# A change to a kernel

A Trainium2 kernel in raw Bass. Each change is traced through the code before it is run; then its result is given, and at the end why.

## The inputs

From the reference program:

~~~python
kernel_name = 'mk_adj_resnorm_d4_adj_256_80f1c6'
~~~

The reference program's inputs, by name, type and shape:

~~~text
x: float32 [128, 64, 256]
adj: float32 [64, 64]
L0_gnn_Wc: float32 [256, 256]
L0_gnn_bc: float32 [256]
L0_gnn_g1: float32 [256]
L0_gnn_be1: float32 [256]
L0_gnn_Wq: float32 [256, 256]
L0_gnn_Wk: float32 [256, 256]
L0_gnn_Wv: float32 [256, 256]
L0_gnn_Wo: float32 [256, 256]
L0_gnn_bo: float32 [256]
L0_gnn_g2: float32 [256]
L0_gnn_be2: float32 [256]
L0_gnn_W1: float32 [256, 512]
L0_gnn_b1: float32 [512]
L0_gnn_W2: float32 [512, 256]
L0_gnn_b2: float32 [256]
L0_gnn_g3: float32 [256]
L0_gnn_be3: float32 [256]
L1_gnn_Wg0: float32 [256, 256]
L1_gnn_bg0: float32 [256]
L1_gnn_Wg1: float32 [256, 256]
L1_gnn_bg1: float32 [256]
L1_gnn_Wih: float32 [4, 1024, 256]
L1_gnn_Whh: float32 [4, 1024, 256]
L1_gnn_bih: float32 [4, 1024]
L1_gnn_bhh: float32 [4, 1024]
L2_gnn_W1: float32 [512, 256]
L2_gnn_b1: float32 [512]
L2_gnn_g1: float32 [512]
L2_gnn_be1: float32 [512]
L2_gnn_W2: float32 [256, 512]
L2_gnn_b2: float32 [256]
L2_gnn_g2: float32 [256]
L2_gnn_be2: float32 [256]
L3_gnn_Wq: float32 [256, 128]
L3_gnn_bq: float32 [128]
L3_gnn_Wk: float32 [256, 128]
L3_gnn_bk: float32 [128]
L3_gnn_Wv: float32 [256, 128]
L3_gnn_bv: float32 [128]
L3_gnn_Wo: float32 [128, 256]
L3_gnn_bo: float32 [256]
L3_gnn_alpha: float32 []
L3_gnn_gamma: float32 []
~~~

## The kernel

This version passes the check below. Parts that the changes do not touch are left out, as marked.

~~~python
from contextlib import ExitStack
import concourse.bass as bass
from concourse import mybir
ALU = mybir.AluOpType
ACT = mybir.ActivationFunctionType
F32 = mybir.dt.float32
F32R = mybir.dt.float32r
AX_X = mybir.AxisListType.X
P = 128
BATCH, NODES, D = 128, 64, 256
TOKENS = BATCH * NODES
KD = D // P
HEADS = 4
HEAD_DIM = D // HEADS
HID0 = 2 * D
HID2 = 2 * D
ATT3 = 128
MAX_SKIP = 4
GATES = 4
EPS = 1e-5
NEG = 1e9
OTHER_GRAPH = 4e9
SQUARINGS = 24
RUN = 3
GROUP = 256
STREAMS = 4
TILES = GROUP // P
TURNS = TOKENS // GROUP // STREAMS
BANKS = 8 // STREAMS
HALF = BANKS // 2
def alone(eng, waits_passed):
    eng.sem_inc(waits_passed, 1)
def ahead(eng, *lists, by=1):
    for group in lists:
        for s in group:
            eng.sem_inc(s, by)
class Chain:
    def __init__(self, eng, sem, per_turn=0):
        self.eng, self.sem, self.per_turn = eng, sem, per_turn
        self.base, self.n = 0, 0
    def turn(self, i):
        assert self.n in (0, self.per_turn), (self.n, self.per_turn)
        self.base, self.n = i * self.per_turn, 0
    def at(self, i, n):
        self.base, self.n = i * self.per_turn, n
    def step(self, ins):
        ins.then_inc(self.sem, 1)
        self.n += 1
    def settle(self):
        self.eng.wait_ge(self.sem, self.base + self.n)
    def end(self):
        assert self.n == self.per_turn, (self.n, self.per_turn)
def weave(eng, turns, plan, part, stage):
    period, lead = plan["period"], plan["lead"]
    late = max(tick for p in ("pe", "act", "dve", "pool", "sp") for tick in plan.get(p, {}).values()) // period
    def round_of(i):
        for at in range(period):
            for s in range(STREAMS):
                for slot, tick in plan[part].items():
                    if tick % period == (at + lead[s]) % period:
                        turn = i + ((at + lead[s]) // period - tick // period)
                        if not isinstance(turn, int) or 0 <= turn < turns:
                            stage(s, slot, turn)
    for i in range(-1, late):
        round_of(i)
    with eng.Fori(late, turns - 1) as i:
        round_of(i)
    for i in range(turns - 1, turns + late):
        round_of(i)
def build_stack(nc, t, out):
    with ExitStack() as ctx:
        build_program(nc, ctx, t, out.rearrange("b n d -> (b n) d"))
def build_program(nc, ctx, t, out_rows):
    def sb(name, shape):
        return ctx.enter_context(nc.sbuf_tensor(name, shape, F32))
    def sem(name):
        return ctx.enter_context(nc.semaphore(name))
    phase_sems = []
    def psem(name):
        phase_sems.append(nc.alloc_semaphore(name))
        return phase_sems[-1]
    def sems(name, n=STREAMS):
        return [psem(f"{name}{s}") for s in range(n)]
    def end_phase():
        nc.clear_and_free_semaphores(list(phase_sems))
        phase_sems.clear()
        nc.all_engine_barrier()
    H = sb("H", [P, KD, BATCH, NODES])
    Hflat = H[:].rearrange("p k b n -> p k (b n)")
    R_WORDS, ARENA = 12288, 6400
    R = ctx.enter_context(nc.sbuf_tensor("R", [P, R_WORDS], F32R))
    arena = sb("arena", [P, ARENA])
    ps = ctx.enter_context(nc.psum_tensor("ps", [P, 8, 512], F32))
    state_rows = [nc.dram_tensor(f"residual{n}", (TOKENS, D), F32).ap() for n in range(2)]
# ... lines 95 to 98 left out
    mask0 = ctx.enter_context(nc.sbuf_tensor("mask0", [P, NODES], F32R))
    bias3 = ctx.enter_context(nc.sbuf_tensor("bias3", [P, 2, P], F32R))
    ident_r = ctx.enter_context(nc.sbuf_tensor("ident_r", [P, P], F32R))
# ... lines 102 to 105 left out
    b1_col = sb("b1_col", [P, HID0 // P])
    MB = HID2 // P
# ... lines 108 to 119 left out
    SETS = 2 * STREAMS
# ... lines 121 to 126 left out
    NJ = 2 * TILES
# ... lines 128 to 130 left out
    STATE_WORDS = KD * TOKENS
    upper = ExitStack()
    H2 = upper.enter_context(nc.sbuf_tensor("H2", [P, KD, BATCH, NODES], F32))
    def region(*pieces):
        at = [0] * len(pieces)
        def take(*dims):
            n = 1
            for x in dims:
                n *= x
            for q, base in enumerate(pieces):
                if at[q] + n <= base.shape[1]:
                    v = base[:, at[q]:at[q] + n]
                    at[q] += n
                    if len(dims) == 2:
                        v = v.rearrange("p (a b) -> p a b", a=dims[0])
                    if len(dims) == 3:
                        v = v.rearrange("p (a b c) -> p a b c", a=dims[0], b=dims[1])
                    if len(dims) == 4:
                        v = v.rearrange("p (a b c d) -> p a b c d", a=dims[0], b=dims[1], c=dims[2])
                    return v
            raise AssertionError((dims, at))
        return take
# ... lines 153 to 159 left out
    W2 = w0(HID0 // P, D)
# ... lines 161 to 163 left out
    Wq_r, Wk_r, Wv_r = (w0r(2, KD, D) for _ in range(3))
    W1_r = w0r(2, KD, HID0)
# ... lines 166 to 178 left out
    def tiles_of(v):
        return v.rearrange("p (t d) -> p t d", t=TILES)
    def blocks_of(v):
        return v.rearrange("p (k n) -> p k n", k=KD)
    def half(s, h):
        b = BANKS * s + HALF * h
        return ps[:, b:b + HALF, :].rearrange("p b w -> p (b w)")
    def token_major(s, h, width=D):
        return half(s, h)[:, 0:TILES * width].rearrange("p (t d) -> p t d", t=TILES)
    def feature_major(s, h):
        return blocks_of(half(s, h))
    def squares(s):
        return ps[:, BANKS * s:BANKS * (s + 1), :].rearrange("p b (c n) -> p (b c) n", n=P)
    def mixed_by_graph(s):
        return ps[:, BANKS * s:BANKS * (s + 1), 0:KD * P].rearrange("p g (c i) -> p g c i", i=NODES)
    def graph_order(v):
        return v.rearrange("p k (n g i) -> p g (k n) i", n=TILES, g=2)
    def part_of(h):
        return slice(NODES * h, NODES * (h + 1))
    def mix_by_graph(pe, s, src, weights):
        alone(pe, waits_passed)
        for k in range(KD):
            for n in range(TILES):
                for c in range(2):
                    for g in range(2):
                        f = k * P + NODES * c
                        mm = pe.matmul(mixed_by_graph(s)[part_of(c), g, TILES * k + n, :],
                                       src[part_of(g), n, f:f + NODES], weights[part_of(g), part_of(g)],
                                       start=True, stop=True)
        return mm
    PIECES = 4
    def add_in_pieces(pool, out, in0, in1):
        words = TILES * D // PIECES
        per_tile = D // words
        for piece in range(PIECES):
            n, f = piece // per_tile, piece % per_tile * words
            ins = pool.tensor_tensor(out[:, n, f:f + words], in0[:, n, f:f + words], in1[:, n, f:f + words], ALU.add)
        return ins
    def over_tiles(v, width=D):
        return v.unsqueeze(1).to_broadcast([P, TILES, width])
    def group_rows(dram):
        return dram.rearrange("(g t p) d -> g p t d", p=P, t=TILES)
    def rows_of_group(view, s, turn):
        return view[bass.ds(turn * STREAMS + s, 1)].rearrange("g p t d -> (g p) t d")
    def columns_of(state, s, turn):
        return state[:, :, bass.ds((turn * STREAMS + s) * GROUP, GROUP)]
    x_rows, out_view = group_rows(t["x"]), group_rows(out_rows)
    state0, state1 = (group_rows(v) for v in state_rows)
    S = range(STREAMS)
    def raw(v):
        return v.bitcast(F32)
    PASSES = ((0, 0), (1, 0), (0, 1))
    def exact_mm(pe, out, lhsT, rhs, start, stop):
        for n, (a, b) in enumerate(PASSES):
            mm = pe.matmul(out, lhsT(a), rhs(b), start=start and n == 0, stop=stop and n == len(PASSES) - 1)
        return mm
# ... lines 235 to 241 left out
    def rows(name):
        return t[name].partition_broadcast(P)
    LN_STATS = 2 * TILES - 1
    def ln_statistics(dve, c, y, s, ready):
        for n in range(TILES):
            c.step(dve.bn_stats(ln_stats[:, s, n, :], y[:, n, :]))
        c.settle()
        alone(dve, waits_passed)
        for n in range(TILES):
            ins = dve.bn_aggr(ln_mv[:, s, n, :], ln_stats[:, s, n, :])
            if n < TILES - 1:
                c.step(ins)
        ins.then_inc(ready, 1)
    def ln_reciprocal(pool, c, s, ready, rstd, count):
        pool.wait_ge(ready, count)
        c.step(pool.tensor_tensor(ln_veps[:, s, :], ln_mv[:, s, :, 1], eps_tile[:, 0:TILES], ALU.add))
        c.settle()
        pool.tensor_tensor(ln_rstd[:, s, :], ln_veps[:, s, :], minus_half[:, 0:TILES], ALU.pow).then_inc(rstd, 1)
    LN_SHIFT = 3
    def ln_reciprocal_and_shift(pool, c, s, ready, rstd, count):
        pool.wait_ge(ready, count)
        c.step(pool.tensor_tensor(ln_veps[:, s, :], ln_mv[:, s, :, 1], eps_tile[:, 0:TILES], ALU.add))
        c.step(pool.tensor_tensor(ln_shift[:, s, :], zeros[:], ln_mv[:, s, :, 0], ALU.subtract))
        c.settle()
        c.step(pool.tensor_tensor(ln_rstd[:, s, :], ln_veps[:, s, :], minus_half[:, 0:TILES], ALU.pow))
        c.settle()
        pool.tensor_tensor(ln_shift[:, s, :], ln_shift[:, s, :], ln_rstd[:, s, :], ALU.mult).then_inc(rstd, 1)
    def ln_apply(act, y, s, rstd, count):
        act.wait_ge(rstd, count)
        for n in range(TILES):
            ins = act.activation(y[:, n, :], y[:, n, :], ACT.Identity, bias=ln_shift[:, s, n:n + 1],
                                 scale=ln_rstd[:, s, n:n + 1])
        return ins
    LN_AFFINE = 2 * TILES
    def ln_affine(dve, c, y, s, g, be, ready, rstd, count, ready_count=None):
        dve.wait_ge(ready, count if ready_count is None else ready_count)
        for n in range(TILES):
            c.step(dve.scalar_tensor_tensor(out=y[:, n, :], in0=y[:, n, :], scalar=ln_mv[:, s, n, 0:1], in1=g,
# ... lines 280 to 289 left out
        def __init__(self, eng, name, per_slot):
            self.per_slot = per_slot
            total = sum(per_slot.values())
            self.chains = [Chain(eng, x, total) for x in sems(name)]
        def enter(self, s, slot, turn):
            c = self.chains[s]
            c.at(turn, sum(n for k, n in self.per_slot.items() if k < slot))
            return c
        def leave(self, s, slot):
            c = self.chains[s]
            want = sum(n for k, n in self.per_slot.items() if k <= slot)
            assert c.n == want, (slot, c.n, want)
# ... lines 302 to 313 left out
    def ps0(b):
        return ps[:, b, :]
# ... lines 316 to 336 left out
    def first(turn):
        return isinstance(turn, int) and turn == 0
# ... lines 339 to 345 left out
    fm = [w0r(2, KD, GROUP) for _ in S]
    flat_at = [buf(HEADS * TILES * P) for _ in S]
    attnT = [v[:, 0:HEADS * P].rearrange("p (h q) -> p h q", h=HEADS) for v in flat_at]
    qkT = [v.rearrange("p (q k n) -> p q k n", q=2, k=KD) for v in flat_at]
    mT = [v.rearrange("p (m n) -> p m n", m=HID0 // P) for v in flat_at]
    def score_blocks(s):
        return ps[:, BANKS * s:BANKS * (s + 1), 0:NJ * NODES].rearrange("p b (c k) -> p b c k", k=NODES)
    def mixed_rows(s):
        return ps[:, BANKS * s:BANKS * (s + 1), 0:KD * P].rearrange("p n (k q) -> p n k q", k=KD)
    def by_graph(v):
        return v.rearrange("p k (g n i) -> p k n g i", g=2, n=TILES)
    def graph_rows(g):
        return slice(NODES * g, NODES * (g + 1))
    def up_ps(s):
        return ps[:, BANKS * s:BANKS * (s + 1), :].rearrange("p b w -> p (b w)").rearrange(
            "p (m n) -> p m n", m=HID0 // P)
    (xr0_loaded, mixed, mixed_ready, product_done, turned, fm_hi, fm_ready,
     var_ready, rstd_ready, x_ready, biased_ready, qkv_done, qkv_ready, sc_done, sc_ready, exp_ready, at_ready,
     atT_ready, up_done, gelu_ready, var2_ready, rstd2_ready, y_made, yx_ready, y_ready, y_stored) = (sems(n) for n in
# ... lines 365 to 369 left out
    FM = 2
# ... lines 371 to 377 left out
    with nc.Block() as block:
        @block.sync
        def _(sp):
# ... lines 381 to 406 left out
            def stage(s, slot, turn):
                if slot == 2 and not (isinstance(turn, int) and turn == TURNS - 1):
                    sp.wait_ge(x_ready[s], 2 * turn + 1)
                    sp.dma_start(xs_t[s], rows_of_group(x_rows, s, turn + 1)).then_inc(xs_loaded[s], 16)
                if slot == 4:
                    sp.wait_ge(yx_ready[s], turn + 1)
                    sp.dma_start(xr0_t[s], rows_of_group(x_rows, s, turn)).then_inc(xr0_loaded[s], 16)
                if slot == 18:
                    sp.wait_ge(y_ready[s], turn + 1)
                    sp.dma_start(rows_of_group(state0, s, turn), y_t[s]).then_inc(y_stored[s], 16)
# ... lines 417 to 419 left out
            for s in S:
                sp.wait_ge(product_done[s], 3 * TURNS)
            sp.dma_start(wstage[0], t["wih"][0]).then_inc(stage_loaded[0], 16)
        @block.gpsimd
        def _(pool):
# ... lines 425 to 435 left out
            c = Chain(pool, pool_steps)
            def link(ins):
                c.step(ins)
                c.settle()
# ... lines 440 to 457 left out
            link(pool.tensor_scalar(ddinv, ident[:], col[:, 5:6], None, ALU.mult))
            pool.tensor_scalar(big, ident[:], col[:, 0:1], None, ALU.mult).then_inc(spread_asked, 1)
            link(pool.tensor_scalar(parent_gamma[:], col[:, 0:1], 0.0, scal[:, 1:2], ALU.is_gt, ALU.mult))
            link(pool.tensor_scalar(rest_gamma[:], parent_gamma[:], -1.0, 1.0, ALU.mult, ALU.add))
# ... lines 462 to 496 left out
                    pool.wait_ge(y_stored[s], 16 * turn + 16)
                    add_in_pieces(pool, x2b_t[s], hb_t[s], over_tiles(b2)).then_inc(biased_ready[s], 1)
                if slot == 16:
                    pool.wait_ge(y_made[s], turn + 1)
                    pool.wait_ge(xr0_loaded[s], 16 * turn + 16)
                    add_in_pieces(pool, y_t[s], y_t[s], xr0_t[s]).then_inc(yx_ready[s], 1)
            weave(pool, TURNS, plan0, "pool", stage)
        @block.scalar
        def _(act):
            act.wait_ge(w0_loaded, 16 * 16)
            for split, w in splits0:
                act.activation(split[:, 0], w, ACT.Copy).then_inc(w0_hi, 1)
            act.wait_ge(small_loaded, 8 * 16)
            def stage(s, slot, turn):
                if slot == 0:
                    act.wait_ge(mixed[s], 2 * turn + 1)
                    act.activation(graph_order(zT_f[s]), mixed_by_graph(s), ACT.Copy).then_inc(mixed_ready[s], 1)
                if slot == 3:
                    act.wait_ge(turned[s], 3 * turn + 1)
                    act.activation(fm[s][:, 0], feature_major(s, 0), ACT.Copy).then_inc(fm_hi[s], 1)
                if slot == 4:
                    act.wait_ge(qkv_done[s], 2 * turn + 1)
                    act.activation(qkT[s][:, 0], feature_major(s, 0), ACT.Copy, scale=float(HEAD_DIM) ** -0.5)
                    act.activation(qkT[s][:, 1], feature_major(s, 1), ACT.Copy).then_inc(qkv_ready[s], 1)
                if slot == 5:
                    act.wait_ge(qkv_done[s], 2 * turn + 2)
                    act.activation(v_t[s], token_major(s, 0), ACT.Copy).then_inc(qkv_ready[s], 1)
                if slot == 7:
                    act.wait_ge(sc_ready[s], turn + 1)
                    for j in range(2 * NJ):
                        ins = act.activation(attn[s][:, j, :], score_blocks(s)[:, j // NJ, j % NJ, :], ACT.Exp,
                                             bias=sm_max[:, s, j:j + 1])
                    ins.then_inc(exp_ready[s], 1)
                if slot == 9:
                    act.wait_ge(turned[s], 3 * turn + 2)
                    act.activation(attnT[s], squares(s)[:, 0:HEADS, :], ACT.Copy).then_inc(atT_ready[s], 1)
                if slot == 10:
                    act.wait_ge(mixed[s], 2 * turn + 2)
                    act.activation(zT_f[s].rearrange("p k (n q) -> p n k q", n=TILES), mixed_rows(s),
                                   ACT.Copy).then_inc(mixed_ready[s], 1)
                if slot == 13:
                    act.wait_ge(turned[s], 3 * turn + 3)
                    act.activation(fm[s][:, 0], feature_major(s, 1), ACT.Copy).then_inc(fm_hi[s], 1)
                if slot == 14:
                    act.wait_ge(up_done[s], turn + 1)
                    for m in range(HID0 // P):
                        ins = act.activation(mT[s][:, m, :], up_ps(s)[:, m, :], ACT.Gelu, bias=b1_col[:, m:m + 1])
                    ins.then_inc(gelu_ready[s], 1)
                if slot == 18:
                    ln_apply(act, y_t[s], STREAMS + s, rstd2_ready[s], 2 * turn + 2).then_inc(y_ready[s], 1)
            weave(act, TURNS, plan0, "act", stage)
        @block.vector
        def _(dve):
            small = Chain(dve, small_steps)
            def link(ins):
                small.step(ins)
                small.settle()
            def sums(part):
                if part == 1:
                    dve.wait_ge(sums_asked, 1)
                    link(dve.tensor_reduce(col[:, 1:2], abd, AX_X, ALU.add))
                    link(dve.tensor_reduce(col[:, 2:3], abdT, AX_X, ALU.add))
                if part == 2:
                    link(dve.tensor_reduce(col[:, 3:4], diag, AX_X, ALU.add))
                    link(dve.tensor_reduce(col[:, 0:1], adj2, AX_X, ALU.add))
                if part == 3:
                    link(dve.tensor_tensor(col[:, 4:5], col[:, 1:2], col[:, 2:3], ALU.add))
                    dve.tensor_tensor(col[:, 4:5], col[:, 4:5], col[:, 3:4], ALU.subtract).then_inc(deg_ready, 1)
            dve.wait_ge(s_loaded, 32)
            link(dve.tensor_tensor(S64[0:NODES], adj2[0:NODES], turned_adj[0:NODES], ALU.add))
            dve.wait_ge(pool_made, 2)
            dve.scalar_tensor_tensor(out=absS[0:NODES, 0:NODES], in0=S64[0:NODES], scalar=-1.0, in1=S64[0:NODES],
                                     op0=ALU.mult, op1=ALU.max).then_inc(sq_ready, 1)
            dve.wait_ge(small_mm, 1)
            link(dve.tensor_reduce(col[0:NODES, 10:11], ps0(1)[0:NODES, 0:NODES + 1], AX_X, ALU.max))
# ... lines 572 to 620 left out
            def split_lo(s, count, half):
                dve.wait_ge(fm_hi[s], count)
                dve.tensor_tensor(fm[s][:, 1], feature_major(s, half), raw(fm[s][:, 0]), ALU.subtract)\
                   .then_inc(fm_ready[s], 1)
            def stage(s, slot, turn):
# ... lines 626 to 629 left out
                if slot == 1:
                    dve.wait_ge(product_done[s], 3 * turn + 1)
                    c.step(dve.tensor_tensor(hb_t[s], token_major(s, 1), over_tiles(bc), ALU.add))
                    c.settle()
                    ln_statistics(dve, c, hb_t[s], s, var_ready[s])
                if slot == 2:
# ... lines 636 to 638 left out
                    dve.scalar_tensor_tensor(out=x1_t[s], in0=hb_t[s], scalar=0.0, in1=xs_t[s],
                                             op0=ALU.max, op1=ALU.add).then_inc(x_ready[s], 1)
                if slot == 6:
                    dve.wait_ge(sc_done[s], turn + 1)
                    dve.tensor_reduce(sm_max[:, s, :].rearrange("p (b c) -> p b c", b=2), score_blocks(s), AX_X,
                                      ALU.max, negate=True).then_inc(sc_ready[s], 1)
                if slot == 8:
                    dve.wait_ge(exp_ready[s], turn + 1)
# ... lines 647 to 652 left out
                if slot == 11:
                    dve.wait_ge(product_done[s], 3 * turn + 2)
                    dve.wait_ge(biased_ready[s], 2 * turn + 1)
                    c.step(dve.tensor_tensor(hb_t[s], token_major(s, 0), x1b_t[s], ALU.add))
# ... lines 657 to 661 left out
                if slot == 15:
                    dve.wait_ge(product_done[s], 3 * turn + 3)
                    dve.wait_ge(biased_ready[s], 2 * turn + 2)
                    c.step(dve.tensor_tensor(y_t[s], token_major(s, 0), x2b_t[s], ALU.add))
# ... lines 666 to 676 left out
        def _(pe):
# ... lines 678 to 683 left out
                pe.matmul(ps0(3)[0:NODES, 0:NODES], P64[0:NODES], P64[0:NODES], start=True, stop=True)\
                  .then_inc(squared, 1)
                if n % RUN == 1:
                    pe.wait_ge(q_ready, n // RUN + 1)
                    pe.matmul(ps0(4)[:, 0:1], ones[0:NODES, :], col[0:NODES, 12:13],
                              start=True, stop=True).then_inc(tr_ready, 1)
            pe.wait_ge(p_ready, SQUARINGS + 1)
            pe.matmul(ps0(3)[0:NODES, 0:NODES], S64[0:NODES], P64[0:NODES], start=True, stop=True)\
              .then_inc(small_mm, 1)
            pe.wait_ge(sq_ready, 2)
            pe.matmul(ps0(2)[:, 0:2], ones[0:NODES, :], col[0:NODES, 14:16], start=True, stop=True)\
              .then_inc(small_mm, 1)
            pe.wait_ge(spread_asked, 1)
            pe.wait_ge(pool_made, 7)
            pe.matmul(spread[:, 0:P], ones, ddinv, start=True, stop=True)
            pe.matmul(spread[:, P:2 * P], ones, big, start=True, stop=True)
            pe.wait_ge(refine_made, 1)
            pe.transpose(refine_ps, refine, ident[:]).then_inc(spread_done, 1)
            pe.wait_ge(w0_loaded, 16 * 16)
            pe.wait_ge(tables_made, 1)
            pe.wait_ge(lnorm_ready, 1)
            def product(out, src, w, blocks=KD):
                for n in range(TILES):
                    for k in range(blocks):
                        mm = pe.matmul(out[:, n, :], src[:, k, n * P:(n + 1) * P], w[:, k, :],
                                       start=(k == 0), stop=(k == blocks - 1))
                return mm
            def product_by_graph(out, src, w):
                for g in range(2):
                    for k in range(KD):
                        mm = exact_mm(pe, out[:, g, :], lambda q: src[:, q, k, g * P:(g + 1) * P],
                                      lambda q: w[:, q, k, :], k == 0, k == KD - 1)
                return mm
            def product_T(out, w, src, blocks):
                for m in range(blocks):
                    for k in range(KD):
                        mm = exact_mm(pe, out[:, m, :], lambda q: w[:, q, k, m * P:(m + 1) * P],
                                      lambda q: src[:, q, k, :], k == 0, k == KD - 1)
                return mm
            def turn_over(out, src):
                for n in range(TILES):
                    for k in range(KD):
                        mm = pe.transpose(out[:, k, n], src[:, n, k * P:(k + 1) * P], ident[:])
                return mm
            def by_tile(v):
                return v.rearrange("p k (n q) -> p k n q", n=TILES)
            def stage(s, slot, turn):
                if slot == 0:
                    if first(turn) and s == STREAMS - 1:
                        pe.wait_ge(late_made, 1)
                    pe.wait_ge(xs_loaded[s], 16 * turn + 16)
                    pe.wait_ge(var2_ready[s], 2 * turn + 1)
                    mix_by_graph(pe, s, xs_t[s], lnormT).then_inc(mixed[s], 1)
                if slot == 1:
                    pe.wait_ge(mixed_ready[s], 2 * turn + 1)
                    product(token_major(s, 1), zT_f[s], Wc).then_inc(product_done[s], 1)
                if slot == 3:
                    pe.wait_ge(x_ready[s], 2 * turn + 1)
                    turn_over(by_graph(feature_major(s, 0)), x1_t[s]).then_inc(turned[s], 1)
                if slot == 4:
                    if first(turn) and s == 0:
                        pe.wait_ge(w0_split, len(splits0))
                    pe.wait_ge(fm_ready[s], FM * turn + 1)
                    product_T(feature_major(s, 0), Wq_r, fm[s], KD)
                    product_T(feature_major(s, 1), Wk_r, fm[s], KD).then_inc(qkv_done[s], 1)
                if slot == 5:
                    pe.wait_ge(qkv_ready[s], 2 * turn + 1)
                    product_by_graph(token_major(s, 0), fm[s], Wv_r).then_inc(qkv_done[s], 1)
                if slot == 6:
                    pe.wait_ge(qkv_ready[s], 2 * turn + 2)
                    for h1 in range(2):
                        pe.matmul(score_blocks(s)[:, h1], ident_r[:],
                                  mask0[:].unsqueeze(1).to_broadcast([P, NJ, NODES]),
                                  start=True, stop=False, skip_group_check=True)
                    for h2 in range(HEADS // 2):
                        for n in range(TILES):
                            c = TILES * h2 + n
                            for g in range(2):
                                q = slice(g * P + NODES * n, g * P + NODES * (n + 1))
                                for h1 in range(2):
                                    f = slice(HEAD_DIM * h1, HEAD_DIM * (h1 + 1))
                                    mm = pe.matmul(score_blocks(s)[graph_rows(g), h1, c, :], qkT[s][f, 0, h2, q],
                                                   qkT[s][f, 1, h2, q], start=False, stop=c == NJ - 1,
                                                   skip_group_check=True)
                    mm.then_inc(sc_done[s], 1)
                if slot == 9:
                    pe.wait_ge(at_ready[s], turn + 1)
                    for j in range(HEADS):
                        mm = pe.transpose(squares(s)[:, j, :], attn_pairs[s][:, j, :], ident[:])
                    mm.then_inc(turned[s], 1)
                if slot == 10:
                    pe.wait_ge(atT_ready[s], turn + 1)
                    alone(pe, waits_passed)
                    for h2 in range(HEADS // 2):
                        for g in range(2):
                            for n in range(TILES):
                                keys = slice(NODES * n, NODES * (n + 1))
                                for h1 in range(2):
                                    h = 2 * h2 + h1
                                    mm = pe.matmul(mixed_rows(s)[HEAD_DIM * h1:HEAD_DIM * (h1 + 1), n, h2, graph_rows(g)],
                                                   v_t[s][keys, g, HEAD_DIM * h:HEAD_DIM * (h + 1)],
                                                   attnT[s][keys, 2 * h1 + h2, graph_rows(g)],
                                                   start=True, stop=True)
                    mm.then_inc(mixed[s], 1)
                if slot == 11:
                    pe.wait_ge(mixed_ready[s], 2 * turn + 2)
                    product(token_major(s, 0), zT_f[s], Wo).then_inc(product_done[s], 1)
                if slot == 13:
                    pe.wait_ge(x_ready[s], 2 * turn + 2)
                    turn_over(by_tile(feature_major(s, 1)), hb_t[s]).then_inc(turned[s], 1)
                if slot == 14:
                    pe.wait_ge(fm_ready[s], FM * turn + 2)
                    product_T(up_ps(s), W1_r, fm[s], HID0 // P).then_inc(up_done[s], 1)
                if slot == 15:
                    pe.wait_ge(gelu_ready[s], turn + 1)
                    product(token_major(s, 0), mT[s], W2, HID0 // P).then_inc(product_done[s], 1)
            weave(pe, TURNS, plan0, "pe", stage)
    end_phase()
    gb = region(H2_words[:, 0:2 * 4096])
    xg, tg, ug = ([gb(G2) for _ in S] for _ in range(3))
    xg_t, ug_t = ([tiles_of(v) for v in b] for b in (xg, ug))
    tg_f = [blocks_of(v) for v in tg]
    gr = region(R[:])
    wg_r = gr(2, 2, KD, D)
    zg = [gr(2, KD, GROUP) for _ in S]
    h1 = [gr(2, KD, GROUP) for _ in S]
    (xg_loaded, ga_done, zg_hi, zg_ready, g0_done, tg_ready, h1_hi, h1_ready, g1_done, ug_ready, gb_done,
     gcn_ready) = (sems(n) for n in ("xg_loaded", "ga_done", "zg_hi", "zg_ready", "g0_done", "tg_ready", "h1_hi",
                                     "h1_ready", "g1_done", "ug_ready", "gb_done", "gcn_ready"))
    wg_hi, wg_ready = psem("wg_hi"), psem("wg_ready")
    ORDER = (3, 2, 1, 0)
    with nc.Block() as block:
        @block.sync
        def _(sp):
            for s in ORDER:
                sp.dma_start(xg_t[s], rows_of_group(state0, s, 0)).then_inc(xg_loaded[s], 16)
            sp.dma_start(wstage[1], t["whh"][1]).then_inc(stage_loaded[1], 16)
            with sp.Fori(0, TURNS - 1) as turn:
                for s in ORDER:
                    sp.wait_ge(ga_done[s], turn + 1)
                    sp.dma_start(xg_t[s], rows_of_group(state0, s, turn + 1)).then_inc(xg_loaded[s], 16)
        @block.scalar
        def _(act):
            act.wait_ge(gcn_loaded, 3 * 16)
            act.activation(wg_r[:, 0], gcn_raw, ACT.Copy).then_inc(wg_hi, 1)
            ahead(act, gcn_ready)
            with act.Fori(0, TURNS) as turn:
                for s in ORDER:
                    act.wait_ge(ga_done[s], turn + 1)
                    act.activation(graph_order(zg[s][:, 0]), mixed_by_graph(s), ACT.Copy).then_inc(zg_hi[s], 1)
                for s in ORDER:
                    act.wait_ge(tg_ready[s], KD * turn + KD)
                    act.activation(h1[s][:, 0], tg_f[s], ACT.Relu).then_inc(h1_hi[s], 1)
                for s in ORDER:
                    act.wait_ge(gb_done[s], turn + 1)
                    for k in range(KD):
                        ins = act.activation(columns_of(Hflat, s, turn)[:, k, :].rearrange("p (n g i) -> p g n i",
                                                                                           n=TILES, g=2),
                                             mixed_by_graph(s)[:, :, TILES * k:TILES * k + TILES, :], ACT.Relu)
                    ins.then_inc(gcn_ready[s], 1)
        @block.vector
        def _(dve):
# ... lines 846 to 848 left out
            def split_mixed(s, turn):
                dve.wait_ge(zg_hi[s], turn + 1)
                dve.tensor_tensor(graph_order(zg[s][:, 1]), mixed_by_graph(s), graph_order(raw(zg[s][:, 0])),
                                  ALU.subtract).then_inc(zg_ready[s], 1)
            def add_mixed_bias(s, turn):
                dve.wait_ge(g0_done[s], turn + 1)
                for k in range(KD):
                    nb = GROUP // NODES
                    by_graph = (tg_f[s][:, k, :], feature_major(s, 1)[:, k, :])
                    o, i = (v.rearrange("p (b n) -> p b n", n=NODES) for v in by_graph)
                    dve.tensor_tensor(o, i, bg0_rows[:, k, :].unsqueeze(1).to_broadcast([P, nb, NODES]),
                                      ALU.add).then_inc(tg_ready[s], 1)
            def split_hidden(s, turn):
                dve.wait_ge(h1_hi[s], turn + 1)
                dve.scalar_tensor_tensor(out=h1[s][:, 1], in0=tg_f[s], scalar=0.0, in1=raw(h1[s][:, 0]),
                                         op0=ALU.max, op1=ALU.subtract).then_inc(h1_ready[s], 1)
            def add_row_bias(s, turn):
                dve.wait_ge(g1_done[s], turn + 1)
                dve.tensor_tensor(ug_t[s], token_major(s, 0), over_tiles(bg1), ALU.add).then_inc(ug_ready[s], 1)
            with dve.Fori(0, TURNS) as turn:
                for s in ORDER:
# ... lines 870 to 909 left out
    LS = 2
    COLS = 512
    upper.close()
    upper = ExitStack()
    R2 = upper.enter_context(nc.sbuf_tensor("R2", [P, STATE_WORDS // 2], F32R))
    late_half = upper.enter_context(nc.sbuf_tensor("late_half", [P, STATE_WORDS // 2], F32))
# ... lines 916 to 925 left out
    SIGM_I, SIGM_F, TANH_G, SIGM_O = 0, 1, 2, 3
    MATRICES = (("wih", 0, (0, 1)), ("whh", 1, (2, 3)), ("wih", 1, (4, 5)), ("wih", 2, (0, 1)),
                ("whh", 2, (4, 5)), ("wih", 3, (2, 3)), ("whh", 3, (0, 1)))
    SLOTS = {(name, p): slots for name, p, slots in MATRICES}
# ... lines 930 to 933 left out
    READY = {(name, p): KD * (n + 1) for n, (name, p, _) in enumerate(MATRICES)}
    def slots_of(n):
        return L2_SLOTS if n == L2_WEIGHTS else MATRICES[n][2]
    def gates_of(j):
        return (SIGM_I, TANH_G, SIGM_F, SIGM_O) if j else (SIGM_I, TANH_G, SIGM_O)
    CHUNKS = {1: [8] * 16, 2: [16] * 8, 3: [22] * 4 + [20] * 2, 4: [32] * 4}
    class Step:
        def __init__(self, p, c, j, nth, gates_before):
            self.p, self.c, self.j, self.s = p, c, j, c % LS
            self.nth, self.gates_before = nth, gates_before
            self.last = j == p - 1
            self.graphs, self.nw = CHUNKS[p][c], NODES // p
            self.first = sum(CHUNKS[p][:c])
            self.cols = self.graphs * self.nw
            self.gates = gates_of(j)
        def window(self):
            return H[:, :, self.first:self.first + self.graphs,
                     self.j:self.j + self.p * (self.nw - 1) + 1:self.p]
        def as_window(self, v):
            return v[:, :, 0:self.cols].rearrange("p k (b w) -> p k b w", b=self.graphs)
        def part(self, v):
            return v[:, :, 0:self.cols]
# ... lines 956 to 962 left out
    def outputs_needed(step):
        need = {}
        for x in steps_l:
            if x.p == step.p - 1 and x.last and x.first < step.first + step.graphs:
                need[x.s] = max(need.get(x.s, 0), x.nth + 1)
        return need
    def gate_ps(q, m, cols):
        return ps[:, KD * q + m, 0:cols]
    FIRST_OF = {p: next(n for n, x in enumerate(steps_l) if x.p == p) for p in range(1, MAX_SKIP + 1)}
    SPLIT_AFTER = {}
    for n, after in enumerate((FIRST_OF[1] + 2, FIRST_OF[1] + 6, FIRST_OF[2] + 2, FIRST_OF[3], FIRST_OF[3] + 4,
                               FIRST_OF[4], FIRST_OF[4] + 4), 1):
# ... lines 975 to 981 left out
    H2 = upper.enter_context(nc.sbuf_tensor("H2_state", [P, KD, BATCH, NODES], F32))
# ... lines 983 to 990 left out
    EARLY_TOKENS = float((TURNS - 1) * STREAMS * GROUP)
# ... lines 992 to 1007 left out
    def early_statistics(dve, c, stats, early, words, m):
        c.step(dve.bn_aggr(bn_mv[:, m, :], stats[:, m, 0:early]))
        c.settle()
        c.step(dve.tensor_copy(stats[:, m, words + 1:words + 2], bn_mv[:, m, 0:1]))
        c.step(dve.tensor_scalar(stats[:, m, words + 2:words + 3], bn_mv[:, m, 1:2], EARLY_TOKENS, None, ALU.mult))
    def fold_batch_norm(dve, c, stats, early, cols, ss, blocks, ready, made):
        c.settle()
        for m in range(blocks):
            c.step(dve.bn_aggr(bn_mv[:, m, :], stats[:, m, early:]))
        c.settle()
        mv = bn_mv[:, 0:blocks, :]
        dve.tensor_scalar(bn_tmp[:, 1, 0:blocks], mv[:, :, 1], EPS, None, ALU.add).then_inc(ready, 1)
        c.step(dve.tensor_tensor(bn_tmp[:, 0, 0:blocks], mv[:, :, 0], cols[:, 0, :], ALU.add))
        c.settle()
# ... lines 1022 to 1029 left out
    LAST = steps_l[-1]
    HEADSTART = (0, 2)
    def begun(s, turn, streams=HEADSTART):
        return isinstance(turn, int) and turn == 0 and s in streams
    with nc.Block() as block:
# ... lines 1035 to 1050 left out
            def stage(s, slot, turn):
                if slot == 3:
                    sp.wait_ge(l1_ready[s], turn + 1)
                    sp.dma_start(rows_of_group(state1, s, turn), ys_t[s]).then_inc(l1_stored[s], 16)
                if slot == 5 and not (isinstance(turn, int) and turn == TURNS - 1):
                    sp.wait_ge(l1_stored[s], 16 * turn + 16)
                    alone(sp, waits_passed)
                    sp.wait_ge(g2_done[s], turn + 1)
                    sp.dma_start(ys_t[s], rows_of_group(state0, s, turn + 1)).then_inc(ys_loaded[s], 16)
# ... lines 1060 to 1063 left out
        def _(pool):
            steps = Steps(pool, "p7_pool", {1: LN_SHIFT})
            pool.memset(bn_stats1[:, :, BN1_WORDS:BN1_WORDS + 1], EARLY_TOKENS).then_inc(bn1_count, 1)
            def stage(s, slot, turn):
                if slot == 1:
                    ln_reciprocal_and_shift(pool, steps.enter(s, slot, turn), s, l1_var[s], l1_rstd[s], turn + 1)
            weave(pool, TURNS, plan2, "pool", stage)
            pool.wait_ge(bn1_var, 1)
            pool.tensor_tensor(bn_tmp[:, 2, 0:MB], bn_tmp[:, 1, 0:MB], minus_half[:, 0:MB], ALU.pow)\
                .then_inc(bn1_pow, 1)
        @block.scalar
        def _(act):
            ahead(act, h2_kept, by=2)
            def load_hidden(s, turn):
                act.wait_ge(h_turned[s], turn + 1)
                act.activation(hs_f[s], columns_of(Hflat, s, turn), ACT.Copy).then_inc(hs_ready[s], 1)
            def stage(s, slot, turn):
                if slot == 0 and not begun(s, turn, HEADSTART + (1,)):
# ... lines 1082 to 1084 left out
                if slot == 3:
                    act.wait_ge(g2_done[s], turn + 1)
                    act.activation(graph_order(ag[s][:, 0]), mixed_by_graph(s), ACT.Copy).then_inc(ag_hi[s], 1)
                    if begun(s, turn, (0,)):
                        for x in steps_l[-LS:]:
                            act.wait_ge(hid_ready[x.s], x.nth + 1)
                if slot == 4:
                    act.wait_ge(up2_done[s], 2 * turn + 1)
                    alone(act, waits_passed)
                    act.activation(columns_of(Hflat, s, turn), feature_major(s, 0), ACT.Copy).then_inc(h2_kept[s], 1)
                if slot == 6:
                    act.wait_ge(up2_done[s], 2 * turn + 2)
# ... lines 1097 to 1099 left out
            def split_weights(n, k):
                act.wait_ge(stage_loaded[n % 2], 16 * (n // 2 + 1) + (16 if n == L2_WEIGHTS else 0))
                act.activation(wslot[slots_of(n)[k]][:, 0, :], wstage[n % 2][:, k, :], ACT.Copy).then_inc(w_hi, 1)
            def split_x(x):
                if x.j == 0:
                    for s, done in outputs_needed(x).items():
                        act.wait_ge(hid_ready[s], done)
                act.activation(x.as_window(xin[x.s][:, 0]), x.window(), ACT.Copy).then_inc(x_hi[x.s], 1)
            for k in range(KD):
                split_weights(0, k)
            for x in steps_l[0:LS]:
                split_x(x)
            for n, x in enumerate(steps_l):
# ... lines 1113 to 1121 left out
                for a, q in enumerate(x.gates):
                    if q == SIGM_F:
                        act.wait_ge(ig_ready[s], sum(1 for y in steps_l[:n + 1] if y.s == s and y.j))
                    if q == SIGM_O:
                        act.wait_ge(cell_ready[s], x.nth + 1)
# ... lines 1127 to 1131 left out
                    for m in range(KD):
                        ins = act.activation(into[q][:, m, 0:x.cols], gate_ps(q, m, x.cols),
                                             ACT.Tanh if q == TANH_G else ACT.Sigmoid,
                                             bias=lstm_bias[:, x.p - 1, 2 * q + m:2 * q + m + 1])
                    ins.then_inc(act_done[s], 1)
                if n + LS < len(steps_l):
                    split_x(steps_l[n + LS])
# ... lines 1139 to 1142 left out
        def _(dve):
            steps = Steps(dve, "p7_dve", {1: 1 + LN_STATS})
            early = Chain(dve, bn_steps)
            def half_statistics(s, turn, h, state):
                dve.wait_ge(h2_kept[s], 2 * turn + h + 3)
                for m in range(KD):
                    dve.bn_stats(bn_stats1[:, KD * h + m, bass.ds((turn * STREAMS + s) * 6, 6)],
                                 columns_of(state, s, turn)[:, m, :]).then_inc(st_taken[s], 1)
# ... lines 1151 to 1172 left out
            def split_weights(n, k):
                dve.wait_ge(w_hi, KD * n + k + 1)
                w = wslot[slots_of(n)[k]]
                dve.tensor_tensor(w[:, 1, :], wstage[n % 2][:, k, :], raw(w[:, 0, :]), ALU.subtract)\
                   .then_inc(w_ready, 1)
            def split_x(x):
                dve.wait_ge(x_hi[x.s], x.nth + 1)
                dve.tensor_tensor(x.as_window(xin[x.s][:, 1]), x.window(), x.as_window(raw(xin[x.s][:, 0])),
                                  ALU.subtract).then_inc(x_ready[x.s], 1)
# ... lines 1182 to 1186 left out
            for n, x in enumerate(steps_l):
# ... lines 1188 to 1193 left out
                else:
# ... lines 1195 to 1197 left out
                    c.settle()
                    dve.wait_ge(ig_ready[s], sum(1 for y in steps_l[:n + 1] if y.s == s and y.j))
                    dve.tensor_tensor(cl, cl, bi, ALU.add).then_inc(cell_ready[s], 1)
                if x is LAST:
# ... lines 1202 to 1277 left out
    WIDE = 2 * GROUP
    WIDES = TOKENS // WIDE
    BUFS = 2
    KH = MB // 2
# ... lines 1282 to 1291 left out
    def wide_cols(state, g):
        return state[:, :, g * WIDE:(g + 1) * WIDE]
    def wide_out(g):
        b = KD * (g % (8 // KD))
        return ps[:, b:b + KD, :]
    def nth(g):
        return g // BUFS
# ... lines 1299 to 1322 left out
    with nc.Block() as block:
# ... lines 1324 to 1330 left out
            def stage(s, slot, turn):
                if slot == 10 and not (isinstance(turn, int) and turn == TURNS - 1):
                    sp.wait_ge(var9[s], 2 * turn + 1)
                    sp.dma_start(xr_t[s], rows_of_group(state1, s, turn + 1)).then_inc(xr_loaded[s], 16)
                if slot == 13:
                    sp.wait_ge(y3_ready[s], turn + 1)
                    sp.dma_start(rows_of_group(out_view, s, turn), y3_t[s]).then_inc(stored[s], 16)
# ... lines 1338 to 1347 left out
            def stage(s, slot, turn):
                if slot == 1:
                    ln_reciprocal_and_shift(pool, steps.enter(s, slot, turn), s, var9[s], rstd9[s], 2 * turn + 1)
                if slot == 12:
                    ln_reciprocal_and_shift(pool, tail.enter(s, slot, turn), STREAMS + s, var9[s], rstd9[s],
                                            2 * turn + 2)
                if slot == 3:
                    pool.wait_ge(x3_ready[s], turn + 1)
                    pool.tensor_tensor(x3b_t[s], x3_t[s], over_tiles(bo3), ALU.add).then_inc(x3b_ready[s], 1)
            weave(pool, TURNS, plan4, "pool", stage)
        @block.scalar
        def _(act):
            def relu(g):
                b = g % BUFS
                for h in range(2):
                    if nth(g):
                        act.wait_ge(split_part[b], MB * (nth(g) - 1) + KH * h + KH)
                    for m in range(KH * h, KH * h + KH):
                        state = (Hflat, H2flat)[m // KD]
                        act.activation(rf32[b][:, m, :], wide_cols(state, g)[:, m % KD, :], ACT.Relu,
                                             bias=bn1_ss[:, 1, m:m + 1], scale=bn1_ss[:, 0, m:m + 1])\
                           .then_inc(relu_part[b], 1)
            def evict(g):
                b = g % BUFS
                act.wait_ge(relu_part[b], MB * nth(g) + MB)
                if g == WIDES - 1:
                    act.wait_ge(last_read, 1)
                    act.activation(wide_cols(Hflat, g)[:, 0, :], wide_out(g)[:, 0, :], ACT.Copy).then_inc(out2_part[b], 1)
                    act.wait_ge(read_half[b], 2 * nth(g) + 2)
                    act.activation(wide_cols(Hflat, g)[:, 1, :], wide_out(g)[:, 1, :], ACT.Copy).then_inc(out2_part[b], 1)
                else:
                    act.wait_ge(read_half[b], 2 * nth(g) + 2)
                    act.activation(wide_cols(Hflat, g), wide_out(g), ACT.Copy).then_inc(out2_part[b], KD)
            for g in range(BUFS):
                relu(g)
# ... lines 1383 to 1387 left out
            def stage(s, slot, turn):
                if slot == 0:
                    act.wait_ge(h9_turned[s], turn + 1)
                    for m in range(KD):
                        ins = act.activation(hs3[s][:, m, :], columns_of(Hflat, s, turn)[:, m, :],
                                             ACT.Identity, bias=bn2_ss[:, 1, m:m + 1], scale=bn2_ss[:, 0, m:m + 1])
                    ins.then_inc(hn_ready[s], 1)
                if slot == 2:
                    ln_apply(act, x3_t[s], s, rstd9[s], 2 * turn + 1).then_inc(x3_ready[s], 1)
                if slot == 3:
                    act.wait_ge(x3_turned[s], turn + 1)
                    act.wait_ge(stored[s], 16 * turn + 16)
                    act.activation(xT3_f[s], feature_major(s, 1), ACT.Copy).then_inc(xT3_ready[s], 1)
                if slot == 4:
                    act.wait_ge(qk3_done[s], turn + 1)
                    for m in range(2):
                        ins = act.activation(qk3[s][:, m, :], feature_major(s, 0)[:, m, :], ACT.Identity,
                                             bias=qk3_bias[:, m:m + 1], scale=1.0 if m else float(ATT3) ** -0.5)
                    ins.then_inc(qk3_ready[s], 1)
                if slot == 5:
                    act.wait_ge(v3_done[s], turn + 1)
                    act.activation(v3[s], token_major(s, 1, ATT3), ACT.Copy).then_inc(v3_ready[s], 1)
                if slot == 7:
                    act.wait_ge(sc3_ready[s], turn + 1)
                    for n in range(TILES):
                        ins = act.activation(bd3[s][:, n, :], token_major(s, 0, P)[:, n, :], ACT.Exp,
                                             bias=sm_max[:, s, n:n + 1])
                    ins.then_inc(exp3_ready[s], 1)
                if slot == 9:
                    act.wait_ge(at3_turned[s], turn + 1)
                    act.activation(atT3[s], token_major(s, 0, P), ACT.Copy).then_inc(atT3_ready[s], 1)
                if slot == 10:
                    act.wait_ge(o3_done[s], turn + 1)
# ... lines 1421 to 1441 left out
            def stats(g):
                b = g % BUFS
                for m in range(KD):
                    dve.wait_ge(out2_part[b], KD * nth(g) + (m + 1 if g == WIDES - 1 else KD))
                    dve.bn_stats(bn_stats2[:, m, 6 * g:6 * g + 6],
                                 wide_cols(Hflat, g)[:, m, :]).then_inc(st2_taken[b], 1)
# ... lines 1448 to 1504 left out
                def part(m, k):
                    return exact_mm(pe, wide_out(g)[:, m, :],
                                    lambda q: l2w2_r[:, q, k, m * P:(m + 1) * P],
                                    lambda q: rr[b][:, q, k, :], k == 0, k == MB - 1)
# ... lines 1509 to 1587 left out
def kernel(**inputs):
# ... lines 1589 to 1592 left out
    def split_rows(w):
        return w.reshape(-1, 128, w.shape[-1]).transpose(1, 0, 2)
    def columns(v):
        return v.reshape(-1, 128).T
# ... lines 1597 to 1619 left out
    for n, v in lay.items():
        v = np.ascontiguousarray(v)
        arrays["in_" + n] = v
        dram[n] = nc.dram_tensor("in_" + n, v.shape, mybir.dt.from_np(v.dtype), kind="ExternalInput").ap()
    out = nc.dram_tensor("out_0", a["x"].shape, F32, kind="ExternalOutput").ap()
# ... lines 1625 to 1627 left out
~~~

## The check

Each version is built for the chip and then run in the instruction-level simulator with its race detector on. The run must end, and the outputs must be finite and agree with the reference within bounds. A version can fail by a data race, a semaphore race, a deadlock, NaN or inf, wrong values, a read of memory that it has not written, or a refusal by the build. The simulator fills memory that was never written with NaN and refuses most reads of bytes that still belong to an earlier tile. The race detector takes semaphore waits and drains, with what follows from them, as order. Queue order serves between TensorE's matmuls and transposes, except in the row-tile case below; on another engine it does not order a compute instruction's write after an earlier compute instruction's read, whatever the distance. It also counts as data races, when nothing orders them, two engines on one PSUM bank and 32-partition quadrant, reads included; two matmuls from different row tiles of one tiling mode into one bank and quadrant; and two Pool instructions in which different Q7 cores both read or both write the same 16 partitions, the cores being counted from each operand's start partition. A wait on an engine's compute instruction covers its earlier compute instructions. Most reads of SBUF or PSUM bytes last written under another tensor's name are refused, padding included.

## Change 1, to the kernel above

~~~diff
--- before.py
+++ after.py
@@ -515,11 +515,13 @@
                     act.wait_ge(turned[s], 3 * turn + 1)
                     act.activation(fm[s][:, 0], feature_major(s, 0), ACT.Copy).then_inc(fm_hi[s], 1)
                 if slot == 4:
-                    act.wait_ge(qkv_done[s], 2 * turn + 1)
-                    act.activation(qkT[s][:, 0], feature_major(s, 0), ACT.Copy, scale=float(HEAD_DIM) ** -0.5)
+                    act.wait_ge(qkv_done[s], 3 * turn + 1)
+                    act.activation(qkT[s][:, 0], feature_major(s, 0), ACT.Copy, scale=float(HEAD_DIM) ** -0.5)\
+                       .then_inc(qkv_ready[s], 1)
+                    act.wait_ge(qkv_done[s], 3 * turn + 2)
                     act.activation(qkT[s][:, 1], feature_major(s, 1), ACT.Copy).then_inc(qkv_ready[s], 1)
                 if slot == 5:
-                    act.wait_ge(qkv_done[s], 2 * turn + 2)
+                    act.wait_ge(qkv_done[s], 3 * turn + 3)
                     act.activation(v_t[s], token_major(s, 0), ACT.Copy).then_inc(qkv_ready[s], 1)
                 if slot == 7:
                     act.wait_ge(sc_ready[s], turn + 1)
@@ -538,10 +540,11 @@
                     act.wait_ge(turned[s], 3 * turn + 3)
                     act.activation(fm[s][:, 0], feature_major(s, 1), ACT.Copy).then_inc(fm_hi[s], 1)
                 if slot == 14:
-                    act.wait_ge(up_done[s], turn + 1)
                     for m in range(HID0 // P):
-                        ins = act.activation(mT[s][:, m, :], up_ps(s)[:, m, :], ACT.Gelu, bias=b1_col[:, m:m + 1])
-                    ins.then_inc(gelu_ready[s], 1)
+                        if m % KD == 0:
+                            act.wait_ge(up_done[s], BANKS * turn + m // KD + 1)
+                        act.activation(mT[s][:, m, :], up_ps(s)[:, m, :], ACT.Gelu, bias=b1_col[:, m:m + 1])\
+                           .then_inc(gelu_ready[s], 1)
                 if slot == 18:
                     ln_apply(act, y_t[s], STREAMS + s, rstd2_ready[s], 2 * turn + 2).then_inc(y_ready[s], 1)
             weave(act, TURNS, plan0, "act", stage)
@@ -702,9 +705,11 @@
             pe.wait_ge(w0_loaded, 16 * 16)
             pe.wait_ge(tables_made, 1)
             pe.wait_ge(lnorm_ready, 1)
-            def product(out, src, w, blocks=KD):
+            def product(out, src, w, blocks=KD, by_block=None):
                 for n in range(TILES):
                     for k in range(blocks):
+                        if by_block and n == 0 and k > 0:
+                            pe.wait_ge(by_block[0], by_block[1] + k + 1)
                         mm = pe.matmul(out[:, n, :], src[:, k, n * P:(n + 1) * P], w[:, k, :],
                                        start=(k == 0), stop=(k == blocks - 1))
                 return mm
@@ -744,13 +749,13 @@
                     if first(turn) and s == 0:
                         pe.wait_ge(w0_split, len(splits0))
                     pe.wait_ge(fm_ready[s], FM * turn + 1)
-                    product_T(feature_major(s, 0), Wq_r, fm[s], KD)
+                    product_T(feature_major(s, 0), Wq_r, fm[s], KD).then_inc(qkv_done[s], 1)
                     product_T(feature_major(s, 1), Wk_r, fm[s], KD).then_inc(qkv_done[s], 1)
                 if slot == 5:
-                    pe.wait_ge(qkv_ready[s], 2 * turn + 1)
+                    pe.wait_ge(qkv_ready[s], 3 * turn + 1)
                     product_by_graph(token_major(s, 0), fm[s], Wv_r).then_inc(qkv_done[s], 1)
                 if slot == 6:
-                    pe.wait_ge(qkv_ready[s], 2 * turn + 2)
+                    pe.wait_ge(qkv_ready[s], 3 * turn + 3)
                     for h1 in range(2):
                         pe.matmul(score_blocks(s)[:, h1], ident_r[:],
                                   mask0[:].unsqueeze(1).to_broadcast([P, NJ, NODES]),
@@ -793,10 +798,12 @@
                     turn_over(by_tile(feature_major(s, 1)), hb_t[s]).then_inc(turned[s], 1)
                 if slot == 14:
                     pe.wait_ge(fm_ready[s], FM * turn + 2)
-                    product_T(up_ps(s), W1_r, fm[s], HID0 // P).then_inc(up_done[s], 1)
+                    for b in range(BANKS):
+                        product_T(feature_major(s, b), W1_r[:, :, :, b * KD * P:(b + 1) * KD * P], fm[s], KD)\
+                            .then_inc(up_done[s], 1)
                 if slot == 15:
-                    pe.wait_ge(gelu_ready[s], turn + 1)
-                    product(token_major(s, 0), mT[s], W2, HID0 // P).then_inc(product_done[s], 1)
+                    product(token_major(s, 0), mT[s], W2, HID0 // P, (gelu_ready[s], HID0 // P * turn))\
+                        .then_inc(product_done[s], 1)
             weave(pe, TURNS, plan0, "pe", stage)
     end_phase()
     gb = region(H2_words[:, 0:2 * 4096])
~~~

### Trace

1. The diff, hunk by hunk.
 - ACT slot 4 and slot 5: `qkv_done[s]` waits go from 2 to 3 counts per turn. The q eviction gains its own `qkv_ready[s]` increment.
 - ACT slot 14: one wait becomes `up_done` at BANKS*turn + m//KD + 1, for m = 0 and m = 2. `gelu_ready[s]` now rises once per m, 4 per turn.
 - PE `product`: new argument `by_block`, with a wait under the condition `n == 0 and k > 0`.
 - PE slot 4, 5 and 6: one more `qkv_done` increment, and thresholds of `qkv_ready` at 3*turn + 1 and 3*turn + 3.
 - PE slot 14: two `product_T` calls, one per bank, each incrementing `up_done`.
 - PE slot 15: `pe.wait_ge(gelu_ready[s], turn + 1)` removed; `by_block` passed instead.

2. Constants. STREAMS = 4, so BANKS = 2 and HALF = 1. TILES = 2, KD = 2, HID0//P = 4. `half(s, h)` is bank 2s+h, and each bank holds 512 fp32. For s = 1: banks 2 and 3.

3. `qkv_done` counts. Per turn PE increments after Wq, after Wk and after Wv, which is 3. Turn 0: values 1, 2, 3. Turn 4: 13, 14, 15. Turn 7 (TURNS = 8192/256/4 = 8): 22, 23, 24. ACT waits 3t+1 before reading bank 2s, 3t+2 before bank 2s+1 and 3t+3 before v. All three match the producer. Only TensorE increments it, and its matmuls complete in program order, so each count names one increment.

4. `qkv_ready` counts. ACT increments after q, after k and after v: 1, 2, 3 in turn 0, and 22, 23, 24 in turn 7. PE slot 5 waits 3t+1, meaning that the q eviction from bank 2s is complete. Could `product_by_graph(token_major(s, 0), ...)` meet ACT still reading? It writes bank 2s, while the k eviction reads bank 2s+1, a different bank. The PSUM page of the Trainium skill puts collisions per bank and quadrant, so these two may overlap. PE slot 6 writes both banks through `score_blocks` and reads both halves of `qkT`. It waits 3t+3, the v increment, and that covers the earlier ACT instructions. This part is sound.

5. Does the earlier q eviction overwrite anything still in use? `qkT` shares `flat_at[s]` with `attnT` and `mT`. The last reader of `mT` is PE slot 15 of the previous turn. ACT writes `qkT[s][:, 0]` only after the Wq increment, which on PE comes after that slot 15, since both use bank 2s in stream order. The 3t+1 wait covers it.

6. PE slot 14 geometry. `up_ps(s)` flattens banks 2s and 2s+1 into 1024 words as m = 4 blocks of 256. Blocks m = 0, 1 lie in bank 2s and m = 2, 3 in bank 2s+1. `feature_major(s, b)[:, m, :]` is block 2b+m. The weight slice `W1_r[:, :, :, b*256:(b+1)*256]`, then `m * P`, gives columns 256b+128m, the same as before for block 2b+m. Shapes [P, 2, KD, 256] suit `product_T`. Each output group finishes before the next `start` in that bank, so clearing `has_written` harms no open group.

7. `up_done` in ACT slot 14. PE increments twice per turn: 1, 2; 9, 10 in turn 4; 15, 16 in turn 7. ACT waits 2t+1 at m = 0 and 2t+2 at m = 2. While ACT reads bank 2s, PE may still write bank 2s+1: different banks. The waits agree.

8. `gelu_ready` in ACT slot 14: 4t+1, 4t+2, 4t+3, 4t+4 for m = 0..3. In `product`, with `by_block[1]` = 4t, the waits at n = 0 are k = 1: 4t+2; k = 2: 4t+3; k = 3: 4t+4. For n = 1 none is needed, since all four have passed. What holds k = 0 at n = 0? The condition is `n == 0 and k > 0`, so no wait stands before it. The call in slot 15 has no `wait_ge` in front any more either.

9. The first matmul of slot 15 in detail, s = 0, t = 0. It reads `mT[0][:, 0, 0:128]`, written by the gelu of m = 0, and it writes `token_major(0, 0)[:, 0, :]`, columns 0..255 of bank 0, with start=True. Those columns are the source of the gelu of m = 0. The gelu of m = 1 reads columns 256..511 of the same bank. Thus there is a read of `mT` unordered against its write, an overwrite of PSUM unordered against its read, and a bank conflict with both the m = 0 and the m = 1 activations. The k = 1 wait at 4t+2 is queued behind this matmul, so it cannot protect it.

10. Could another wait on PE supply the order indirectly? Between PE slots 14 and 15 of stream s, `weave` may place stages of other streams that wait on ACT counters such as `qkv_ready` or `atT_ready`. If such an ACT increment followed the gelu of stream s, it would cover this one. `plan0` is left out, so steady-state rounds cannot be ruled on.

11. The drain of the last turn can be ruled on if a stream's ticks follow its slot numbers, as its dependencies suggest. Take the stream furthest behind (smallest lead, last in s on a tie), turn 7. The other streams are at the same point or ahead. PE has no slot above 15, so the only foreign PE work after this stream's slot 14 is another stream's slot 14 or slot 15. Slot 15 of that stream waits on its own gelus, which ACT issued before the gelus of the last stream. Its slot 14 waits on `fm_ready`, from a split belonging to the same earlier stream. Neither gives evidence that the last stream's gelus have finished. So at least that slot 15 is unordered.

12. Deadlock check. No threshold exceeds its supply: `gelu_ready` 32 at t = 7 against 32 increments, `up_done` 16 against 16, `qkv_done` and `qkv_ready` 24 against 24. ACT's gelus need only PE slot 14, which precedes slot 15 in the PE queue. No cycle appears.

13. Operand legality. The added increments sit on ordinary ACT and PE instructions, `feature_major(s, b)` is defined for b = 0 and 1, and no new buffer is made. A missing-data read is also imaginable, but `flat_at[s]` already holds `qkT` and `attnT` words under the same tensor, so the stale read is of written bytes.

14. Weighing. The qkv and up handshakes close. The opening matmul of slot 15 has lost the only printed wait that ordered it after the gelus, on both `mT` block 0 and bank 2s. Wrong values could follow from the stale block, yet the detector meets the unordered accesses first. Forecast: a data race between PE slot 15 and ACT slot 14.

Verdict before the run: it fails with a data race (chance of passing: 4 in 100).

### Result

The version failed with a data race.

~~~text
RaceCondition: Single-core race (core 0)
READ(H2) without proper synchronization with prior op WRITE(H2) which is Activation instruction #64, but this READ is only synchronized with Activation instructions through #63.
Prior Instruction I-922 : ACT Activation wait:S[up_done3]>=1 out=[dt.float32@H2_set+5120:[[16384, 128], [1, 256]]] in=[dt.float32@ps_set+3072:[[4096, 128], [1, 256]], dt.float32@b1_col_set:[[4, 128], [1, 1]], 1, 0] func=ActivationFunctionType.Gelu  update:S[gelu_ready3]++1
Current Instruction I-2965 :  PE Matmult out=[dt.float32@ps_set+3072:[[4096, 128], [1, 256]]] in=[dt.float32@H2_set+13056:[[16384, 128], [1, 256]], dt.float32@H2_set+5120:[[16384, 128], [1, 128]]] start_tensor_calc=True stop_tensor_calc=False tile_size=(128, 128) tile_position=(0, 0) 
~~~

## Trying a fix

Step 9 found this fault, with s = 0. In the message s = 3: Activation #64 (I-922) is the m = 0 gelu, writing `mT[3]` at H2+5120 and reading bank 6 (ps+3072). PE's I-2965 is the k = 0 matmul, synchronized only through #63.

~~~diff
--- before.py
+++ after.py
@@ -709,6 +709,6 @@
                 for n in range(TILES):
                     for k in range(blocks):
-                        if by_block and n == 0 and k > 0:
-                            pe.wait_ge(by_block[0], by_block[1] + k + 1)
+                        if by_block and n == 0:
+                            pe.wait_ge(by_block[0], by_block[1] + max(k + 1, KD))
                         mm = pe.matmul(out[:, n, :], src[:, k, n * P:(n + 1) * P], w[:, k, :],
                                        start=(k == 0), stop=(k == blocks - 1))
~~~

The k = 0 matmul now waits for 4t+2, so both gelus that read bank 2s are complete before it overwrites that bank; 4t+1 would leave m = 1 reading it. The waits for k = 0..3 are 4t+2, 4t+2, 4t+3 and 4t+4, all supplied by gelus that need only slot 14, so no deadlock follows. The later gelus read bank 2s+1. The remaining risk is a left-out user of a recounted semaphore, or a second race that this one hid. Chance of passing: 91 in 100.

The patched version passed the check.

The run confirms that a wait for 4t+2 before the opening matmul, with the later block waits, passes the check; the patched version was not run on a chip. The patch cures the fault. It gives up only the start of slot 15 before gelu 1 ends, which the shared bank forbids anyway. The repeated 4t+2 wait at k = 1 adds no order. The run did not test the 4t+1 alternative.

## Why change 1 failed

The deciding rule is in the code and the message: a consumer on another engine needs an order after its producer, from a wait on the producer's increment, on a later increment of that engine that covers it, or through a chain of such waits. Before the change, `pe.wait_ge(gelu_ready[s], turn + 1)` gave it for all four gelus at once, because the increment sat on the last one.

A chip is exposed too. The Trainium skill's architecture page says that engines run in parallel and are ordered only by semaphores, and its PSUM page makes a TensorE write beside a ScalarE read in one bank and quadrant a hardware error.

The trace in hindsight. Steps 8 and 9 decided it, and they hold. The message shows the `mT` read for stream 3. The PSUM half of step 9 is not named as the race, though the printed operands overlap there.

Steps 10 and 11 rested on the left-out `plan0`; step 11 argued from the last turn on assumed ticks, whereas the message's `up_done3`>=1 is the turn 0 threshold. The result settles the doubt of step 10 for that pair: no other wait supplied the order. Step 5 also leaned on an unprinted slot order. The patched version keeps the qkv and `up_done` changes of steps 3 to 7, so the simulator accepts those handshakes.

To carry over. When one whole-result wait is split into per-block waits inside a loop, check which wait precedes the first instruction, and that it covers both the first block read and every pending reader, on another engine, of the PSUM bank and quadrants being overwritten. The cover may come from an earlier wait or from a chain of waits.
